# A change to a kernel

A Trainium2 kernel in raw Bass. Each change is traced through the code before it is run; then its result is given, and at the end why.

## The inputs

From the reference program:

~~~python
kernel_name = 'mk_flamingo_gated_d2_seqx_r8_c8ef26'
~~~

The reference program's inputs, by name, type and shape:

~~~text
x: float32 [64, 64, 128]
ctx_2048: float32 [64, 64, 256]
mask_BxS2_if0: int32 [64, 64]
g_xattn: float32 [2]
g_ffn: float32 [2]
L0_xattn_w_qkv: float32 [384, 128]
L0_xattn_w_proj: float32 [128, 128]
L0_xattn_b_proj: float32 [128]
L0_ffn_gate_w: float32 [128, 8]
L0_ffn_sh_gate: float32 [128, 256]
L0_ffn_sh_up: float32 [128, 256]
L0_ffn_sh_down: float32 [256, 128]
L0_ffn_rt_gate: float32 [8, 128, 256]
L0_ffn_rt_up: float32 [8, 128, 256]
L0_ffn_rt_down: float32 [8, 256, 128]
L1_xattn_W_in: float32 [128, 128]
L1_xattn_b_in: float32 [128]
L1_xattn_g_res: float32 [128]
L1_xattn_g_init: float32 [256]
L1_ffn_router_w: float32 [8, 128]
L1_ffn_router_b: float32 [8]
L1_ffn_expert_w: float32 [8, 128, 128]
L1_ffn_expert_b: float32 [8, 128]
~~~

## The kernel

This version passes the check below. Parts that the changes do not touch are left out, as marked.

~~~python
from contextlib import ExitStack
import numpy as np
import concourse.bass as bass
from concourse import mybir
F32 = mybir.dt.float32
F16 = mybir.dt.float16
BF16 = mybir.dt.bfloat16
I32 = mybir.dt.int32
U32 = mybir.dt.uint32
ALU = mybir.AluOpType
ACT = mybir.ActivationFunctionType
AX = mybir.AxisListType
ds = bass.ds
P = 128
CREDIT = 2
TURN = 4
EPS = 1e-5
class Tile:
    def __init__(self, n, turn=None, unroll=TURN):
        self.n, self.turn = n, turn
        self.t = n if turn is None else n + unroll * turn
        self.pair = n // 2 if turn is None else n // 2 + unroll // 2 * turn
        self.quad = n // 4 if turn is None else n // 4 + turn
        self.par, self.slot = n % 2, n % 4
    def cols(self, width):
        return ds(self.t * width, width)
    def done(self, per_tile=1, event=0):
        return (self.t + CREDIT) * per_tile + event + 1
    def freed(self, per_tile=1, event=0, back=None):
        back = CREDIT * per_tile if back is None else back
        return (self.t + CREDIT) * per_tile + event + 1 - back
    def quad_done(self, per_quad=1, event=0):
        return (self.quad + 1) * per_quad + event + 1
# ... lines 34 to 41 stand in the diff
        if lead:
            lead(s)
        peeled(s)
        if early:
            early(s)
    if before_loop:
        before_loop()
    with eng.Fori(0, (tiles - first) // unroll) as turn:
        for k in range(unroll):
            step(lambda lag: Tile(first + k - lag, turn, unroll))
    for s in range(tiles, tiles + depth):
        peeled(s)
        if drain:
            drain(s - tiles)
def walk_flat(tiles, depth, step):
    for s in range(tiles + depth):
        step(lambda lag: Tile(s - lag) if 0 <= s - lag < tiles else None)
def flamingo_gated_two_layers(nc, x, ctx_k, ctx_v_swapped, consts, gates, w_qkv, w_proj, b_proj, gate_w,
                              sh_gate_up, sh_down, rt_gate_up, rt_down, patch_mask, w_in, b_in, g_res, g_init,
                              router_w, router_b, expert_w, expert_b, out):
    NT = x.shape[1] // P
    D = P
    H, HD = 16, 8
    HG, G = 4, 4
    SEQ = 64
    E = 8
# ... lines 68 to 73 stand in the diff
    EARLY = NC // 2
    LAGS = 6
    REGION = NT * P + P
    SPARE = NS - NT
    DW = D + 1
    AHEAD = 3
    with ExitStack() as ctx:
        def sb(name, shape, dt=F32):
            return ctx.enter_context(nc.sbuf_tensor(name, shape, dt))
        def sem(name):
            return ctx.enter_context(nc.semaphore(name))
        X = sb("X", [P, NT * D])
        CK = sb("CK", [P, NT * D])
        CV = sb("CV", [P, NT * D])
        VALL = sb("VALL", [P, NT * DW])
        CW = [P, P, P, P, E, E, NS, 1, SEQ, TURN * E, HG]
        CO = [sum(CW[:i]) for i in range(len(CW))]
        cst = sb("cst", [P, sum(CW)])
        identf, upper, ones, decay, exp_no, exp_no8, tile_start, patch_no, place_no, regions, in_group = (
            cst[:, o:o + w] for o, w in zip(CO, CW))
        ident16 = sb("ident16", [P, P], F16)
        halfneg = sb("halfneg", [P, 1])
        epsc = sb("epsc", [P, 1])
        gate = sb("gate", [P, 4])
        tgate = sb("tgate", [P, 4])
        wqkv = sb("wqkv", [P, 3 * D])
        wproj = sb("wproj", [P, D])
        bproj = sb("bproj", [P, D])
        st = sb("st", [P, 2, 6])
        mv = sb("mv", [P, 2, 2])
# ... lines 104 to 135 left out
        before = sb("before", [P, 1, E], BF16)
# ... lines 137 to 146 left out
        tcmp = spare[:, 512:512 + NS * E].rearrange("p (s e) -> p s e", e=E)
        tjump = spare[:, 832:832 + NS * E].rearrange("p (s e) -> p s e", e=E)
        texpf = sb("texpf", [P, NS])
        texp = sb("texp", [P, NS // 4], I32)
        rowf = sb("rowf", [P, NS])
        rows_of = sb("rows_of", [P, NS], I32)
# ... lines 153 to 184 left out
        minus = sb("minus", [P, 2])
        halves = sb("halves", [P, 2])
        ve2 = sb("ve2", [P, 2])
        xr = sb("xr", [P, 2, D])
        xrT = sb("xrT", [P, 2, P])
        str_ = sb("str_", [P, 2, 6])
        rstdr = sb("rstdr", [P, NT])
        mv2 = sb("mv2", [P, 2, 2])
        xnT4 = sb("xnT4", [P, 4, P])
        hn, hnT = on, onT
        hp = sg
        dp = pexp[:, 0:2, :]
        late_sg = spare[:, 512:512 + 2 * 512].rearrange("p (i t) -> p i t", i=2)
        def shared_act(c, i):
            return pexp[:, 2 * (c % 2) + i, :] if c < EARLY else pexp[:, 2 + i, :]
        def shared_sg(c, i):
            return sg[:, i, :] if c < EARLY else late_sg[:, i, :]
        def gate_bank(c, i):
            return 2 * i if c < EARLY else 4
        def down_bank(c):
            return 4 + c % 2 if c < EARLY else 6
        pick = zeros[:, 0:2 * CT * P].rearrange("p (s t) -> p s t", s=2)
        plug = XNT[:, 0:NT * SEQ]
        DP = CV
        rbs = sb("rbs", [P, E], BF16)
        mx8 = sb("mx8", [P, 2, 8])
        ix8 = sb("ix8", [P, 2, 8], U32)
        picked = sb("picked", [P, 2, 2, E], F16)
        mask1 = sb("mask1", [P, 2, 3 * 32], F16)
        mask1T = sb("mask1T", [3 * 32, 2, P], BF16)
        z = vp.rearrange("p s b h c -> p s (b h c)").rearrange("p s (e t) -> p s e t", e=E)
        ROWS = E * REGION + SPARE * P
        sorted_x = nc.dram_tensor("sorted_x", (ROWS, DW), F32).ap()
        sorted_y = nc.dram_tensor("sorted_y", (NS * P, D), F32).ap()
        plugs = nc.dram_tensor("plugs", (NT * PAIRS, SEQ), F32).ap()
        PS = ctx.enter_context(nc.psum_tensor("PS", [P, 8, 512], F32))
        def parts(par, w, col, step, width):
            pitch = (H + 1) * 32
            flat = stack[:, par].rearrange("p w h c -> p (w h c)")[:, w * pitch:]
            if w == 2:
                return flat[:, 0:H * 32].rearrange("p (h c) -> p h c", c=32)[:, :, col:col + width]
            rows = flat[:, col:col + 2 * (pitch + step)].rearrange("p (w x) -> p w x", w=2)
            return rows[:, :, 0:H * 32].rearrange("p w (h c) -> p w h c", c=32)[:, :, :, 0:width]
        def twice_over(src):
            return src.unsqueeze(2).to_broadcast([P, H, 2, HD])
        def own_half(slot):
            return ktp[:, slot].rearrange("p (b x) -> p b x", b=2)[:, :, 0:G * P].rearrange("p b (g t) -> p b g t", g=G)[:, :, :, 0:SEQ]
        def ctx_half(slot):
            skewed = ktp[:, slot, SEQ:SEQ + 2 * 7 * SEQ].rearrange("p (b k t) -> p b k t", b=2, t=SEQ)
            return skewed[:, :, 0:7:2, :]
        def by_seq(bank):
            return bank.rearrange("p (g b t) -> p b g t", g=G, b=2)
        def bank16(b):
            return PS[:, b, :].bitcast(F16)
        TILE_CHUNKS = [(0, 2), (2, 8), (8, NT)]
        x_in = [sem(f"x_in{c}") for c in range(3)]
        ck_in = [sem(f"ck_in{c}") for c in range(3)]
        cv_in = [sem(f"cv_in{c}") for c in range(3)]
        consts_in = sem("consts_in")
        weights_in = sem("weights_in")
        weights_ready = sem("weights_ready")
        pool_consts = sem("pool_consts")
        gates_ready = sem("gates_ready")
        names = ("stats moments normed var_eps rstd_ready bias_added hi_ready v_kept lo_ready "
                 "ctx_hi v_half ctx_stacked xnT_done qkv_done xnT_kept qk_turned ctx_turned q_kept q_spread "
                 "k_kept ctx_kept scored maxed max_turned max_kept scored_t exped v_spread averaged "
                 "o_kept o_turned recip_ready o_normed on_turned on_kept projected x_updated")
        S = {n: sem("a_" + n) for n in names.split()}
# ... lines 253 to 280 left out
        stored = [sem(f"stored{c}") for c in range(4)]
# ... lines 282 to 297 left out
        def arrived(eng, sems, tile):
            if tile is not None and tile.turn is None:
                for c, (lo, _) in enumerate(TILE_CHUNKS):
# ... lines 301 to 310 left out
        def _(sp):
            sp.dma_start(X[:, 0:2 * D], x[:, 0:2 * D]).then_inc(x_in[0], 16)
            sp.dma_start(cst[:], consts).then_inc(consts_in, 16)
            sp.dma_start(CK[:, 0:2 * D], ctx_k[:, 0:2 * D]).then_inc(ck_in[0], 16)
            sp.dma_start(wqkv[:], w_qkv).then_inc(weights_in, 16)
            sp.dma_start(gate[:], gates).then_inc(consts_in, 16)
            sp.dma_start(pm_i[:], patch_mask).then_inc(mask_in, 16)
            sp.dma_start(wproj[:], w_proj).then_inc(weights_in, 16)
            sp.dma_start(bproj[:], b_proj).then_inc(weights_in, 16)
            sp.dma_start(gatew[:], gate_w).then_inc(weights_in, 16)
            for c in range(3):
                lo, hi = TILE_CHUNKS[c]
                if c:
                    sp.dma_start(X[:, lo * D:hi * D], x[:, lo * D:hi * D]).then_inc(x_in[c], 16)
                    sp.dma_start(CK[:, lo * D:hi * D], ctx_k[:, lo * D:hi * D]).then_inc(ck_in[c], 16)
                sp.dma_start(CV[:, lo * D:hi * D], ctx_v_swapped[:, lo * D:hi * D]).then_inc(cv_in[c], 16)
            for dst, src in ((shgu, sh_gate_up),):
                sp.dma_start(dst[:], src).then_inc(more_in, 16)
            def step(stage):
                a = stage(3)
                if a:
                    sp.wait_ge(S["max_kept"], a.done())
                    for hg in range(HG):
                        sp.dma_start(qbd[32 * hg + 24:32 * hg + 25, a.slot, :, hg, :],
                                     mT[HG * hg:HG * hg + G, a.par, :]).then_inc(shift_placed[a.par], 16)
            walk(sp, NT, LAGS, step)
            sp.wait_ge(tails_known, 1)
            for e in range(E):
                tail = sp.value_load(cnti[0:1, 0, e:e + 1], min_val=0, max_val=ROWS - P)
                sp.dma_start(sorted_x[ds(tail, P)], zeros[:, 0:DW]).then_inc(tails_zero, 16)
            sp.wait_ge(rows_known, 1)
            sp.wait_ge(spare_zero, 16)
            sp.wait_ge(tails_zero, 16 * E)
            sp.wait_ge(scattered, 16 * NT)
            def load_and_store(stage):
                l, d = stage(0), stage(7)
                if l:
                    if not (l.turn is None and l.n < 4):
                        sp.wait_ge(S["e_acted"], l.freed(back=4))
                    row = sp.value_load(rows_of[0:1, ds(l.t, 1)], min_val=0, max_val=ROWS - P)
                    sp.dma_start(xs[:, l.slot, :], sorted_x[ds(row, P)]).then_inc(xs_in[l.slot], 16)
# ... lines 352 to 358 stand in the diff
                    sp.wait_ge(S["l_out_ready"], o.done())
                    sp.dma_start(out[:, o.cols(D)], X[:, o.cols(D)]).then_inc(out_done, 16)
            walk(sp, NT, 12, store_out)
            sp.wait_ge(out_done, 16 * NT)
        @block.gpsimd
        def _(pool):
            credit(pool, ("rstd_ready", 1), ("var_eps", 1), ("bias_added", 1), ("v_spread", 1),
                   ("v_half", 1), ("r_copied", 1), ("r_var_eps", 1),
                   ("r_kept", 1))
            quad_credit(pool, ("k_score", 1), ("k_summed", 3))
            credit(pool, *((n, 1) for n in "l_x2 l_vars l_roots l_means l_shifts l_added".split()))
            pool.memset(halfneg[:], -0.5)
            pool.memset(epsc[:], EPS)
            pool.memset(two_eps[:, 0:1], EPS * EPS / (1 + EPS))
            pool.memset(two_eps[:, 1:2], EPS)
            pool.memset(minus[:], -1.0)
            pool.memset(halves[:], -0.5)
            pool.memset(b1[:], 0.0)
            pool.memset(stack[:], 0.0)
            pool.memset(vp[:], 1.0).then_inc(pool_consts, 1)
            pool.wait_ge(pool_consts, 1)
            pool.memset(stack[:, :, 1:3, 0:H, 24:25], 1.0)
            pool.memset(zeros[:], 0.0).then_inc(pool_consts, 1)
            pool.wait_ge(pool_consts, 2)
            late_loads = ((shd, sh_down), (rdn, rt_down), (w1, expert_w), (winT, w_in), (gres, g_res),
                          (rw1, router_w), (rb1, router_b), *((b1[32 * k:32 * k + E], expert_b) for k in range(3)),
                          *((ginit4[:, q * D:q * D + D], g_init) for q in range(CT)),
                          *((binB4[:, q * D:q * D + D], b_in) for q in range(CT)), (rgu, rt_gate_up))
            def step(stage):
                l, f, a, m, c, k, e, o = (stage(i) for i in (0, 1, 4, 7, 9, 13, 14, 16))
# ... lines 389 to 396 left out
                if a:
# ... lines 398 to 402 left out
                    for half in range(2):
                        if half:
# ... lines 405 to 407 left out
                        rows = slice(64 * half, 64 * half + 64)
                        pool.tensor_copy(vp[rows, a.par, half, :, 0:HD],
                                         XN2[rows, a.t, 0:D].rearrange("p (h d) -> p h d", h=H))
                        pool.tensor_copy(vp[rows, a.par, 1 - half, :, 0:HD],
                                         CV[rows, a.cols(D)].rearrange("p (h d) -> p h d", h=H))\
                            .then_inc(S["v_spread" if half else "v_half"], 1)
# ... lines 414 to 421 left out
                if f:
                    pool.wait_ge(S["normed"], f.done())
                    if f.turn is None and f.n == 0:
# ... lines 425 to 449 left out
                    for dst, src in late_loads[2 * l.n - 4:2 * l.n - 2]:
                        pool.dma_start(dst[:], src).then_inc(late_in, 16)
                    if l.n == 2:
                        pool.dma_start(sorted_x[E * REGION:ROWS].rearrange("(p r) d -> p (r d)", p=P), zeros[:])\
                            .then_inc(spare_zero, 16)
            walk_flat(NT, 16, step)
            pool.wait_ge(plug_step, 2)
            pool.dma_start(plugs, pm[:, 3, :]).then_inc(plug_out, 16)
            pool.wait_ge(plug_out, 16)
            pool.wait_ge(S["h_lifted"], Tile(EARLY - 1).done(2, 1))
            for q in range(PAIRS):
                rows = slice(SEQ * q, SEQ * q + SEQ)
                pool.dma_start(plug[rows].rearrange("p (t s) -> p t s", t=NT),
                               plugs.rearrange("(t q) s -> q t s", q=PAIRS)[q:q + 1].to_broadcast([SEQ, NT, SEQ]))\
                    .then_inc(plug_in, 16)
            pool.wait_ge(sq_summed, 2 * NC + 2)
            for q in range(PAIRS):
                pool.dma_start(ssv[SEQ * q:SEQ * q + SEQ, 1, :], ssv[SEQ * (1 - q):SEQ * (2 - q), 0, :])\
                    .then_inc(swap_in, 16)
            pool.wait_ge(swap_in, 32)
            pool.tensor_tensor(crms[:], ssk[:], ssv[:, 1, :], ALU.add).then_inc(crms_step, 1)
            pool.wait_ge(crms_step, 1)
            pool.tensor_scalar(crms[:], crms[:], 0.5 / D, EPS, ALU.mult, ALU.add).then_inc(crms_step, 1)
            pool.wait_ge(crms_step, 2)
            for part in (slice(0, 2 * CT), slice(2 * CT, NT)):
                columns = part.stop - part.start
                pool.tensor_tensor(crms[:, part], crms[:, part], halfneg[:].to_broadcast([P, columns]), ALU.pow)\
                    .then_inc(crms_step, 1)
            def gather(t):
                pool.indirect_dma_start(out=XN2[:, t, 0:D], out_offset=None, in_=sorted_y,
# ... lines 480 to 487 stand in the diff
                x, v, f, a = (stage(i) for i in (0, 2, 4, 6))
                if x:
                    if x.t + AHEAD < NT:
                        gather(x.t + AHEAD)
                    if x.slot == 0:
                        pool.wait_ge(S["h_added"], Tile(x.quad).done())
                    pool.wait_ge(y_in[x.slot], 16 * (x.quad + 1))
                    pool.tensor_tensor(X[:, x.cols(D)], X[:, x.cols(D)], XN2[:, x.t, 0:D], ALU.add)\
                        .then_inc(S["l_x2"], 1)
                if v or a:
                    turn = v.done() if v else a.done() + 4
                    both = slice(0 if v else 1, 2 if a else 1)
                    par = (v or a).par
                    if v:
                        pool.wait_ge(S["l_moments"], v.done())
                        pool.wait_ge(S["l_hn_ready"], v.freed())
                    if a:
                        pool.wait_ge(S["l_moments2"], a.done())
                        pool.wait_ge(S["l_normed"], a.freed())
                    pool.tensor_tensor(vv[:, par, both], mm[:, par, both, 1], two_eps[:, both], ALU.add)\
                        .then_inc(S["l_vars"], 1)
                    pool.tensor_tensor(nm[:, par, both], mm[:, par, both, 0], minus[:, both], ALU.mult)\
                        .then_inc(S["l_means"], 1)
                    pool.wait_ge(S["l_vars"], turn)
                    pool.tensor_tensor(roots[:, par, both], vv[:, par, both], halves[:, both], ALU.pow)\
                        .then_inc(S["l_roots"], 1)
                    pool.wait_ge(S["l_means"], turn)
                    pool.wait_ge(S["l_roots"], turn)
                    pool.tensor_tensor(shifts[:, par, both], nm[:, par, both], roots[:, par, both], ALU.mult)\
                        .then_inc(S["l_shifts"], 1)
                if f:
                    pool.wait_ge(S["l_hn_ready"], f.done())
                    if f.slot == 0:
                        pool.wait_ge(S["c_put"], Tile(f.quad).done())
# ... lines 522 to 525 left out
        def _(act):
# ... lines 527 to 544 left out
            def step(stage):
# ... lines 546 to 567 left out
                if w:
                    if not (w.turn is None and w.n < 2):
# ... lines 570 to 589 left out
                if l:
                    if l.turn is None and l.n == 0:
# ... lines 592 to 601 left out
            def shared_gate(c, i):
                act.wait_ge(S["h_lifted"], Tile(c).done(2, i))
                act.wait_ge(S["h_acted"], Tile(c).freed(2, i, back=2))
# ... lines 605 to 607 left out
            def gates_in_drain(k):
                if k == 5:
                    act.wait_ge(S["o_turned"], Tile(NT - 1).done())
                    shared_gate(0, 0)
                elif k == 6:
                    shared_gate(0, 1)
                    shared_gate(1, 0)
                elif k == 7:
                    shared_gate(1, 1)
                    act.wait_ge(late_in, 16 * 19)
                    scaled_by_gate(rdn[:, 0:512], 2)
                elif k == 8:
                    shared_gate(2, 0)
                    scaled_by_gate(rdn[:, 512:1024], 2)
                elif k == 9:
                    shared_gate(2, 1)
                    scaled_by_gate(rdn[:, 1024:1536], 2)
                elif k == 10:
                    shared_gate(3, 0)
                    scaled_by_gate(rdn[:, 1536:2048], 2)
                elif k == 11:
                    shared_gate(3, 1)
            walk(act, NT, 12, step, lambda: act.wait_ge(ck_in[2], 16), drain=gates_in_drain)
            act.wait_ge(S["h_acted"], Tile(EARLY - 1).done(2, 1))
            def sorted_step(stage):
                l, f, s, a = stage(0), stage(2), stage(3), stage(4)
                if s:
                    act.wait_ge(S["e_acted"], s.freed())
                    act.wait_ge(S["e_lifted"], s.done())
                    nc.scalar.activation(sg[:, s.par, 0:FF], PS[:, 2 + s.par, 0:FF], ACT.Silu,
                                         scale=xs[:, s.slot, D:DW]).then_inc(S["e_gated"], 1)
                if f:
                    act.wait_ge(S["e_lifted"], f.freed())
                    act.wait_ge(S["e_turned"], f.done())
                    nc.scalar.copy(xsT[:, f.par, :], PS[:, f.par, 0:P]).then_inc(S["e_turned_kept"], 1)
                if a:
                    act.wait_ge(S["e_down"], a.freed())
                    act.wait_ge(S["e_act_turned"], a.done())
                    nc.scalar.copy(act2T[:, a.par, :], PS[:, 4 + a.par, 0:FF]).then_inc(S["e_act_kept"], 1)
                if l and l.turn is not None and l.par == 0:
                    half = l.slot // 2
                    act.wait_ge(sq_summed, 2 * l.turn + half + 1)
                    nc.scalar.activation(squares[:, 2 * half + 1, :], (CK, CV)[half][:, ds(l.turn * (CT * D), CT * D)], ACT.Square)\
                        .then_inc(squared, 1)
# ... lines 652 to 663 stand in the diff
                for q in range(CT):
                    t = CT * c + q
                    last = nc.scalar.activation(hp[:, l.par, q * D:q * D + D], CK[:, t * D:t * D + D], ACT.Copy,
                                                scale=crms[:, t:t + 1])
                last.then_inc(S["c_hp_ready"], 1)
            def filling(s):
                if s + 1 < NC:
                    patches(s + 1)
                if s < NC:
                    shared_gate(EARLY + s // 2, s % 2)
            patches(0)
            def last_step(stage):
                l, f, n, b, m = (stage(i) for i in (3, 4, 7, 8, 10))
                if l:
                    act.wait_ge(S["l_hnT_done"], l.freed())
                    act.wait_ge(S["l_shifts"], l.done())
                    nc.scalar.activation(hn[:, l.par, :], X[:, l.cols(D)], ACT.Identity,
                                         bias=shifts[:, l.par, 0:1], scale=roots[:, l.par, 0:1]).then_inc(S["l_hn_ready"], 1)
                if n:
                    act.wait_ge(S["l_xnT_done"], n.freed())
                    act.wait_ge(S["l_shifts"], n.done() + 4)
                    nc.scalar.activation(xn[:, n.par, :], X[:, n.cols(D)], ACT.Identity, bias=shifts[:, n.par, 1:2],
                                         scale=roots[:, n.par, 1:2]).then_inc(S["l_normed"], 1)
                if f:
                    act.wait_ge(S["l_mixed"], f.freed())
                    act.wait_ge(S["l_hnT_done"], f.done())
                    nc.scalar.copy(hnT[:, f.par, :], PS[:, 0, 0:P]).then_inc(S["l_hnT_kept"], 1)
                if b:
                    if not (b.turn is None and b.n < 2):
                        act.wait_ge(S["l_masked"], b.freed(back=4))
# ... lines 694 to 699 left out
            walk(act, NT, 12, last_step, early=filling)
        @block.vector
        def _(dve):
# ... lines 703 to 706 left out
            credit(dve, ("h_acted", 2), ("h_added", 1), ("e_acted", 1), ("e_kept", 1),
# ... lines 708 to 763 left out
            def step(stage):
# ... lines 765 to 781 left out
                if l and l.turn is None and l.n == 6:
# ... lines 783 to 835 left out
            def shared_product(c, i):
                if i == 0:
                    dve.wait_ge(S["h_down"], Tile(c).freed(back=2 if c < EARLY else 1))
                dve.wait_ge(S["h_gated"], Tile(c).done(2, i))
                dve.tensor_tensor(shared_act(c, i), PS[:, gate_bank(c, i) + 1, :], shared_sg(c, i), ALU.mult)\
                    .then_inc(S["h_acted"], 1)
            def shared_add(c):
                dve.wait_ge(S["h_down"], Tile(c).done())
                xc = X[:, c * CT * D:(c + 1) * CT * D]
                dve.tensor_tensor(xc, PS[:, down_bank(c), :], xc, ALU.add).then_inc(S["h_added"], 1)
            def products_in_drain(k):
# ... lines 847 to 849 left out
                elif k == 5:
                    dve.wait_ge(S["averaged"], Tile(NT - 1).done(4, 3))
                    shared_product(0, 0)
                elif k == 6:
                    shared_product(0, 1)
                elif k == 7:
# ... lines 856 to 858 left out
                elif k == 8:
                    shared_product(2, 0)
                elif k == 9:
                    shared_product(2, 1)
                    shared_add(1)
                elif k == 10:
                    shared_product(3, 0)
                elif k == 11:
                    shared_product(3, 1)
                    shared_add(2)
            walk(dve, NT, 13, step, lambda: dve.wait_ge(x_in[2], 16), drain=products_in_drain)
# ... lines 870 to 883 left out
            then(dve.tensor_tensor(tcmp[:], tile_start.unsqueeze(2).to_broadcast([P, NS, E]),
                                   cnt[:, 2, :].unsqueeze(1).to_broadcast([P, NS, E]), ALU.is_ge))
            then(dve.tensor_tensor(tjump[:], tcmp[:], cnt[:, 3, :].unsqueeze(1).to_broadcast([P, NS, E]), ALU.mult))
# ... lines 887 to 908 left out
                    .then_inc(ends_here, 1)
            def any_of_half(w, seen):
                dve.wait_ge(ends_here, seen)
                into = pcmp[:, :, 0:w] if w > 1 else pm[:, 1, :].unsqueeze(2)
                dve.tensor_tensor(into, pcmp[:, :, 0:w], pcmp[:, :, w:2 * w], ALU.max).then_inc(ends_here, 1)
            def boundaries():
                dve.wait_ge(ends_here, 10)
                dve.tensor_tensor_scan(pm[:, 2, :], onesf[0:SEQ, 0:SEQ], pm[:, 1, :], -1.0, ALU.mult, ALU.add)\
                    .then_inc(plug_step, 1)
                dve.wait_ge(plug_step, 1)
                dve.tensor_scalar(pm[:, 3, :], pm[:, 2, :], 0.0, float(SEQ - 1), ALU.max, ALU.min).then_inc(plug_step, 1)
            def split_router_bias():
                dve.memset(rbs[:], 0.0).then_inc(bias_ready, 1)
                dve.tensor_scalar(rb1[:], rb1[:], 1.0 / 32, None, ALU.mult).then_inc(bias_ready, 1)
                dve.wait_ge(bias_ready, 2)
                dve.tensor_copy(rbs[0:32], rb1[0:32]).then_inc(bias_ready, 1)
                for rows, had in ((slice(32, 64), 3), (slice(64, 96), 6)):
                    dve.tensor_copy(rbs[rows], rb1[rows]).then_inc(bias_ready, 1)
                    dve.wait_ge(bias_ready, had + 1)
                    dve.tensor_tensor(rb1[rows], rb1[rows], rbs[rows], ALU.subtract).then_inc(bias_ready, 1)
                    dve.wait_ge(bias_ready, had + 2)
                    dve.tensor_copy(rbs[rows], rb1[rows]).then_inc(bias_ready, 1)
                rows = slice(64, 96)
                dve.wait_ge(bias_ready, 9)
                dve.tensor_tensor(rb1[rows], rb1[rows], rbs[rows], ALU.subtract).then_inc(bias_ready, 1)
                dve.wait_ge(bias_ready, 10)
                dve.tensor_copy(rbs[rows], rb1[rows]).then_inc(bias_ready, 1)
            def plugs_early(s):
                if s < 4:
                    all_pairs(s)
# ... lines 939 to 953 stand in the diff
                    dve.tensor_copy(b1s[:], b1[:]).then_inc(bias_ready, 1)
                    dve.tensor_scalar(winT[:], winT[:], gres[:], tgate[:, 1:2], ALU.mult, ALU.mult)\
                        .then_inc(bias_ready, 1)
                    mid, low = slice(32, 64), slice(64, 96)
                    dve.wait_ge(bias_ready, 15)
                    dve.tensor_tensor(b1[:], b1[:], b1s[:], ALU.subtract).then_inc(bias_ready, 1)
                    dve.wait_ge(bias_ready, 16)
                    dve.tensor_copy(b1s[mid], b1[mid]).then_inc(bias_ready, 1)
                    dve.tensor_copy(b1s[low], b1[low]).then_inc(bias_ready, 1)
                    dve.wait_ge(bias_ready, 18)
                    dve.tensor_tensor(b1[low], b1[low], b1s[low], ALU.subtract).then_inc(bias_ready, 1)
                    dve.wait_ge(bias_ready, 19)
                    dve.tensor_copy(b1s[low], b1[low]).then_inc(bias_ready, 1)
            def sorted_step(stage):
                l, s, d = stage(0), stage(3), stage(6)
                if d:
                    dve.wait_ge(S["e_down"], d.done())
                    if not (d.turn is None and d.n < 4):
                        dve.wait_ge(stored[d.slot], 16 * d.quad)
                    dve.tensor_copy(YS[:, d.slot, :], PS[:, 6 + d.par, 0:D]).then_inc(S["e_kept"], 1)
                if s:
                    dve.wait_ge(S["e_act_turned"], s.freed())
                    dve.wait_ge(S["e_gated"], s.done())
                    dve.scalar_tensor_tensor(out=hact[:, s.par, 0, 0:FF], in0=PS[:, 2 + s.par, FF:2 * FF],
                                             scalar=xs[:, s.slot, D:DW], in1=sg[:, s.par, 0:FF],
                                             op0=ALU.mult, op1=ALU.mult).then_inc(S["e_acted"], 1)
                if l and l.turn is not None and l.par == 1:
                    half = l.slot // 2
                    dve.wait_ge(squared, 2 * l.turn + half + 1)
# ... lines 983 to 989 stand in the diff
                    dve.wait_ge(plug_in, 32)
                    dve.wait_ge(spare_zero, 16)
                    dve.wait_ge(tails_zero, 16 * E)
                dve.wait_ge(S["c_placed"], l.freed())
                for q in range(PAIRS):
                    rows = slice(SEQ * q, SEQ * q + SEQ)
                    last = dve.tensor_scalar(
                        pick[rows, l.par, :].rearrange("p (t s) -> p t s", t=CT)[:, :, SEQ * q:SEQ * q + SEQ],
                        plug[rows, c * CT * SEQ:(c + 1) * CT * SEQ].rearrange("p (t s) -> p t s", t=CT),
                        patch_no[rows], None, ALU.is_equal)
                last.then_inc(S["c_picked"], 1)
            def depooled(c):
# ... lines 1002 to 1008 stand in the diff
            def put_down(c):
                dve.wait_ge(S["c_placed"], Tile(c).done())
                dve.tensor_tensor(DP[:, c * CT * D:(c + 1) * CT * D], PS[:, 3, :], binB4[:], ALU.add)\
# ... lines 1012 to 1018 stand in the diff
                if s < NC:
                    depooled(s)
                    pick_plugs(s)
                if s % 2 == 0 and 2 <= s <= NC:
                    shared_add(EARLY + s // 2 - 1)
            def last_step(stage):
                w, a, r, m, o = (stage(i) for i in (1, 6, 9, 10, 12))
                if w:
                    dve.wait_ge(S["l_x2"], w.done())
                    dve.bn_stats(st[:, w.par, :], X[:, w.cols(D)]).then_inc(S["l_stats"], 1)
                if a:
                    dve.wait_ge(S["l_added"], a.done())
                    dve.wait_ge(S["l_mixed"], a.done())
                    dve.tensor_tensor(X[:, a.cols(D)], PS[:, 1, 0:D], X[:, a.cols(D)], ALU.add).then_inc(S["l_x3"], 1)
                if w:
                    dve.wait_ge(S["l_shifts"], w.freed())
                    dve.wait_ge(S["l_stats"], w.done())
                    dve.nop(nofuse=True)
                    dve.bn_aggr(mm[:, w.par, 0, :], st[:, w.par, :]).then_inc(S["l_moments"], 1)
                if a:
                    dve.wait_ge(S["l_x3"], a.done())
                    dve.nop(nofuse=True)
                    dve.bn_stats(str_[:, a.par, :], X[:, a.cols(D)]).then_inc(S["l_stats2"], 1)
                if r:
                    dve.wait_ge(S["l_routed"], r.done())
                    dve.nop(nofuse=True)
                    dve.max(mx8[:, r.par, :], PS[:, 3, 0:E]).then_inc(S["l_choice"], 1)
                if a:
                    dve.wait_ge(S["l_shifts"], a.freed() + 4)
# ... lines 1048 to 1078 left out
            walk(dve, NT, 12, last_step, early=filling)
        @block.tensor
        def _(pe):
# ... lines 1082 to 1085 left out
            credit(pe, *((n, 1) for n in ("h_down e_turned e_act_turned e_lifted e_down c_depooled c_placed l_hnT_done "
# ... lines 1087 to 1129 left out
            def shared_lift(c, i):
                if (c, i) == (0, 0):
                    pe.wait_ge(more_in, 16)
                    pe.wait_ge(S["maxed"], Tile(NT - 1).done(4, 3))
                    pe.wait_ge(S["exped"], Tile(NT - 1).done(4, 3))
                pe.wait_ge(S["r_xnT_kept"], Tile(CT * c + CT - 1).done())
                back = 2 if c < EARLY else 1
                pe.wait_ge(S["h_acted"], Tile(c).freed(2, i, back=back))
# ... lines 1138 to 1142 left out
            def shared_down(c):
                if c == 0:
                    pe.wait_ge(shd_ready, 1)
                    pe.wait_ge(S["v_kept"], Tile(NT - 1).done())
                    pe.wait_ge(S["lo_ready"], Tile(NT - 1).done())
                if c == 1:
                    pe.wait_ge(S["o_normed"], Tile(NT - 1).done())
                pe.wait_ge(S["h_acted"], Tile(c).done(2, 1))
                pe.wait_ge(S["h_added"], Tile(c).freed(back=2 if c < EARLY else 1))
# ... lines 1152 to 1157 left out
            def shared_in_drain(k):
# ... lines 1159 to 1161 left out
                elif k == 6:
                    shared_down(0)
                    shared_lift(1, 1)
                elif k == 7:
                    shared_lift(2, 0)
                    shared_down(1)
                elif k == 8:
                    shared_lift(2, 1)
                elif k == 9:
                    shared_lift(3, 0)
                elif k == 10:
                    shared_down(2)
                    shared_lift(3, 1)
                elif k == 12:
# ... lines 1176 to 1183 left out
            def step(stage):
# ... lines 1185 to 1210 left out
                if m and m.turn is None and m.n == NT - 1:
                    shared_lift(1, 0)
                if ro and ro.turn is None and ro.n == NT - 1:
# ... lines 1214 to 1283 left out
            walk(pe, NT, 13, step, drain=shared_in_drain)
# ... lines 1285 to 1288 left out
            pe.wait_ge(S["h_added"], Tile(EARLY - 1).done())
            def sorted_step(stage):
                f, s, a, b = (stage(i) for i in range(2, 6))
                if s:
                    e_lift = pe.snap(expert_of[s.slot], min_val=0, max_val=E - 1)
                    pe.wait_ge(S["e_acted"], s.freed())
                    pe.wait_ge(S["e_turned_kept"], s.done())
                    nc.tensor.matmul(PS[:, 2 + s.par, :], xsT[:, s.par, :], rgu[:, ds(e_lift * (2 * FF), 2 * FF)],
                                     start=True, stop=True).then_inc(S["e_lifted"], 1)
                if f:
                    pe.wait_ge(S["e_turned_kept"], f.freed())
                    pe.wait_ge(xs_in[f.slot], 16 * (f.quad + 1))
                    nc.tensor.transpose(PS[:, f.par, 0:P], xs[:, f.slot, 0:D], identf).then_inc(S["e_turned"], 1)
                if b:
                    e_down = pe.snap(expert_of[b.slot], min_val=0, max_val=E - 1)
                    pe.wait_ge(S["e_kept"], b.freed())
                    pe.wait_ge(S["e_act_kept"], b.done())
                    for i in range(2):
                        last = nc.tensor.matmul(PS[:, 6 + b.par, 0:D], act2T[:, b.par, i * P:i * P + P],
                                                rdn[:, ds(e_down * FF + i * D, D)], start=(i == 0), stop=(i == 1))
                    last.then_inc(S["e_down"], 1)
                if f:
                    if f.slot == 0:
                        pe.reg_mov(four_experts, pe.value_load(texp[0:1, ds(f.quad, 1)],
                                                               min_val=0, max_val=E ** 4 - 1))
                    four = pe.snap(four_experts, min_val=0, max_val=E ** 4 - 1)
                    pe.reg_mov(expert_of[f.slot], four // E ** f.slot % E)
                if a:
                    pe.wait_ge(S["e_act_kept"], a.freed())
                    pe.wait_ge(S["e_acted"], a.done())
                    for i in range(2):
# ... lines 1320 to 1327 stand in the diff
                pe.wait_ge(S["c_hp_ready"], f.done())
                nc.tensor.matmul(PS[:, 7, :], decay, hp[:, f.par, :], start=True, stop=True).then_inc(S["c_depooled"], 1)
            def place_patches(c):
                l = Tile(c)
                pe.wait_ge(S["c_put"], l.freed(back=1))
                pe.wait_ge(S["c_dp_kept"], l.done())
                pe.wait_ge(S["c_picked"], l.done())
                for q in range(CT):
                    at = slice(q * P, q * P + P)
                    last = nc.tensor.matmul(PS[:, 3, at], pick[:, l.par, at], dp[:, l.par, at], start=True, stop=True)
                last.then_inc(S["c_placed"], 1)
            def filling(s):
                if 1 <= s <= NC:
                    place_patches(s - 1)
                if s < NC:
                    depool(s)
                if s % 2 == 0 and 2 <= s <= NC:
                    shared_down(EARLY + s // 2 - 1)
                if s < NC:
                    shared_lift(EARLY + s // 2, s % 2)
                if s == NC + 1:
                    pe.wait_ge(S["c_put"], Tile(NC - 1).done())
                    pe.wait_ge(S["h_added"], Tile(NC - 1).done())
            pe.wait_ge(bias_ready, 20)
            pe.wait_ge(late_ready, 8)
            def last_step(stage):
                f, s, b, r, m, y = (stage(i) for i in (4, 5, 8, 9, 10, 11))
                if r:
                    pe.wait_ge(S["l_choice"], r.freed(4, 1, back=4))
                    pe.wait_ge(S["l_xnT_kept"], r.done())
# ... lines 1358 to 1397 left out
            walk(pe, NT, 12, last_step, lead=filling)
# ... lines 1399 to 1411 left out
def kernel(**inputs):
# ... lines 1413 to 1449 left out
    args = [nc.dram_tensor(k, v.shape, _mybir.dt.from_np(v.dtype), kind="ExternalInput").ap() for k, v in arrays.items()]
    args.append(nc.dram_tensor("out_dram", (128, nt * 128), _mybir.dt.float32, kind="ExternalOutput").ap())
# ... lines 1452 to 1454 left out
~~~

## The check

Each version is built for the chip and then run in the instruction-level simulator with its race detector on. The run must end, and the outputs must be finite and agree with the reference within bounds. A version can fail by a data race, a semaphore race, a deadlock, NaN or inf, wrong values, a read of memory that it has not written, or a refusal by the build. The simulator fills memory that was never written with NaN and refuses most reads of bytes that still belong to an earlier tile.

## Change 1, to the kernel above

~~~diff
--- before.py
+++ after.py
@@ -34,8 +34,8 @@
     def quad_freed(self, per_quad=1, event=0):
         return self.quad * per_quad + event + 1
 def walk(eng, tiles, depth, step, before_loop=None, unroll=TURN, lead=None, early=None, drain=None):
-    first = -(-depth // unroll) * unroll
-    assert tiles % unroll == 0 and tiles > first
+    first = depth + (tiles - depth) % unroll
+    assert tiles > first
     def peeled(s):
         step(lambda lag: Tile(s - lag) if 0 <= s - lag < tiles else None)
     for s in range(first):
@@ -68,6 +68,7 @@
     FF = 256
     PAIRS = P // SEQ
     NS = (NT * P + E * (P - 1)) // P
+    STEPS = NS
     NS += -NS % TURN
     CT = 4
     NC = NT // CT
@@ -352,7 +353,7 @@
                 if d:
                     sp.wait_ge(S["e_kept"], d.done())
                     sp.dma_start(sorted_y[ds(d.t * P, P)], YS[:, d.slot, :]).then_inc(stored[d.slot], 16)
-            walk(sp, NS, 7, load_and_store)
+            walk(sp, STEPS, 7, load_and_store)
             def store_out(stage):
                 o = stage(12)
                 if o:
@@ -480,8 +481,8 @@
                                         in_offset=bass.IndirectOffsetOnAxis(ap=places[:, t:t + 1], axis=0))\
                     .then_inc(y_in[t % 4], 16)
             pool.wait_ge(places_known, 1)
-            for done in stored:
-                pool.wait_ge(done, 16 * (NS // 4))
+            for k, done in enumerate(stored):
+                pool.wait_ge(done, 16 * len(range(k, STEPS, 4)))
             for t in range(AHEAD):
                 gather(t)
             def last_step(stage):
@@ -652,12 +653,12 @@
             def gated_early(s):
                 if s < 4:
                     scaled_by_gate(*((ginit4[:], 1), (binB4[:], 1), (w1[:, 0:512], 3), (w1[:, 512:1024], 3))[s])
-            walk(act, NS, 7, sorted_step, early=gated_early)
+            walk(act, STEPS, 7, sorted_step, early=gated_early)
             def patches(c):
                 l = Tile(c)
                 if c == 0:
                     act.wait_ge(crms_step, 3)
-                    act.wait_ge(S["e_acted"], Tile(NS - 1).done())
+                    act.wait_ge(S["e_acted"], Tile(STEPS - 1).done())
                 if c == 2:
                     act.wait_ge(crms_step, 4)
                 act.wait_ge(S["c_depooled"], l.freed())
@@ -939,15 +940,14 @@
                 elif s == 4:
                     any_of_half(32, 4)
                     any_of_half(16, 5)
+                    any_of_half(8, 6)
                 elif s == 5:
-                    any_of_half(8, 6)
                     any_of_half(4, 7)
                     any_of_half(2, 8)
                     any_of_half(1, 9)
+                    boundaries()
                 elif s == 6:
-                    boundaries()
                     split_router_bias()
-                elif s == 7:
                     dve.tensor_scalar(b1[:], b1[:], tgate[0:3 * 32, 3:4], None, ALU.mult).then_inc(bias_ready, 1)
                     dve.tensor_scalar(gres[:], gres[:], (1 + EPS) ** -0.5, None, ALU.mult).then_inc(bias_ready, 1)
                     dve.wait_ge(bias_ready, 13)
@@ -983,7 +983,7 @@
                     into = ssk[:, ds(l.turn * CT, CT)] if half == 0 else ssv[:, 0, ds(l.turn * CT, CT)]
                     dve.tensor_reduce(into, squares[:, 2 * half + 1, :].rearrange("p (t d) -> p t d", t=CT), AX.X, ALU.add)\
                         .then_inc(sq_summed, 1)
-            walk(dve, NS, 7, sorted_step, early=plugs_early)
+            walk(dve, STEPS, 7, sorted_step, early=plugs_early)
             def pick_plugs(c):
                 l = Tile(c)
                 if c == 0:
@@ -1002,7 +1002,7 @@
                 f = Tile(c)
                 if c == 0:
                     dve.wait_ge(late_ready, 6)
-                    dve.wait_ge(S["e_act_turned"], Tile(NS - 1).done())
+                    dve.wait_ge(S["e_act_turned"], Tile(STEPS - 1).done())
                 dve.wait_ge(S["c_placed"], f.freed())
                 dve.wait_ge(S["c_depooled"], f.done())
                 dve.tensor_tensor(dp[:, f.par, :], PS[:, 7, :], ginit4[:], ALU.mult).then_inc(S["c_dp_kept"], 1)
@@ -1012,7 +1012,7 @@
                     .then_inc(S["c_put"], 1)
             def filling(s):
                 if s == 0:
-                    dve.wait_ge(S["e_down"], Tile(NS - 1).done())
+                    dve.wait_ge(S["e_down"], Tile(STEPS - 1).done())
                 if 1 <= s <= NC:
                     shared_product(EARLY + (s - 1) // 2, (s - 1) % 2)
                     put_down(s - 1)
@@ -1320,8 +1320,8 @@
                         last = nc.tensor.transpose(PS[:, 4 + a.par, i * P:i * P + P],
                                                    hact[:, a.par, 0, i * P:i * P + P], identf)
                     last.then_inc(S["e_act_turned"], 1)
-            walk(pe, NS, 7, sorted_step)
-            pe.wait_ge(S["e_kept"], Tile(NS - 1).done())
+            walk(pe, STEPS, 7, sorted_step)
+            pe.wait_ge(S["e_kept"], Tile(STEPS - 1).done())
             def depool(c):
                 f = Tile(c)
                 pe.wait_ge(S["c_dp_kept"], f.freed(back=1))
~~~

### Trace

1. The diff, hunk by hunk.
 - `walk`: `first` becomes `depth + (tiles - depth) % unroll`, and the divisibility assert goes.
 - Sizes: `STEPS = NS` is taken before `NS` is rounded up to a multiple of 4.
 - SP: `load_and_store` walks `STEPS` (touches `xs`, `xs_in`, `sorted_y`, `stored`).
 - Pool: the waits on `stored[k]` become `16 * len(range(k, STEPS, 4))`.
 - ACT: `sorted_step` walks `STEPS`; the `e_acted` wait in `patches` uses `STEPS - 1`.
 - DVE: `plugs_early` moves `any_of_half(8, 6)` to s=4 and `boundaries()` to s=5, and merges s=7 into s=6 (`ends_here`, `plug_step`, `bias_ready`).
 - DVE: the walk uses `STEPS`; the waits on `e_act_turned` and `e_down` use `STEPS - 1`.
 - PE: `sorted_step` walks `STEPS`; the `e_kept` wait uses `STEPS - 1`.

2. Sizes. The drain code uses chunks 0 to 3 as the early ones, so `EARLY` is 4, `NC` 8 and `NT` 32. Then `NS = (4096 + 8*127)//128 = 39`, rounded to 40. The gap 832 − 512 = 320 = 40·8 between `tcmp` and `tjump` agrees. So `STEPS` = 39.

3. Does the new `first` alter the other walks? With 32 tiles: depth 6 gives 6 + 26%4 = 8 (old 8); depth 12 gives 12 + 20%4 = 12 (old 12); depth 13 gives 13 + 19%4 = 16 (old 16). They are the same. For the sorted walk, the old value was 8 with (40−8)/4 = 8 turns; the new value is 7 + 32%4 = 7 with (39−7)/4 = 8 turns. Steps 0..6 are peeled, 7..38 looped, 39..45 drained.

4. Tile arithmetic at the odd start. In the loop `stage(0)` has n = 7, 8, 9, 10, so slots 3, 0, 1, 2, and `quad = n//4 + turn` gives 1, 2, 2, 2 at turn 0. That is t//4 for t = 7..10, and it stays right in later turns because each adds 4 to t. Slots and parities remain true to the tile number.

5. Are 39 tiles enough? Eight experts each waste at most 127 rows, so the tiles in use are at most floor(5112/128) = 39. `stored[0..2]` take 10 stores each and `stored[3]` takes 9 (tiles 3..35), equal to `len(range(k, 39, 4))`. The Pool waits are met exactly.

6. `plugs_early` is called for s in 0..6 only, since `first` is 7; the old s=7 body therefore had to move, and it did. `any_of_half` waits for 4, 5, 6, 7, 8, 9 in order, and `boundaries` waits for 10, which the call `any_of_half(1, 9)` supplies. In `split_router_bias` the increments reach 11; the two `tensor_scalar` on `b1` and `gres` make 13, and `wait_ge(bias_ready, 13)` follows. Both the order and the counts hold.

7. The side work in the loop depends on `l.turn`, `l.par` and `l.slot`, so the shifted start matters there. ACT: `if l and l.turn is not None and l.par == 0`, `half = l.slot // 2`, wait `sq_summed >= 2 * l.turn + half + 1`, then a Square with `.then_inc(squared, 1)`. DVE: `l.par == 1`, wait `squared >= 2 * l.turn + half + 1`, then a reduce with `.then_inc(sq_summed, 1)`.
 - Old order, n = 8, 9, 10, 11: ACT half 0 at k=0, DVE half 0 at k=1, ACT half 1 at k=2, DVE half 1 at k=3.
 - New order, n = 7, 8, 9, 10: DVE half 1 at k=0 (slot 3), ACT half 0 at k=1 (slot 0), DVE half 0 at k=2 (slot 1), ACT half 1 at k=3 (slot 2).

8. Turn 0 by hand. DVE at step 7 waits for `squared >= 0 + 1 + 1 = 2`. ACT gives `squared` 1 at step 8 and 2 only at the end of step 10. The Pool wait `2 * NC + 2` = 18 against 16 reduces shows `sq_summed` starting at 2, so ACT's own waits (1 and 2) do not block. The printed increments of `squared` are these alone, and a head start on it would have let the passing kernel reduce before the Square wrote.

9. Question: can ACT run ahead to the end of step 10 while DVE sits in step 7? Before its `l` block, ACT step 10 does `s = stage(3)` = tile 7: `act.wait_ge(S["e_acted"], s.freed())`, which is 7 + 2 + 1 − 2 = 8. DVE starts `e_acted` with its credit of 2 from `credit(dve, ... ("e_acted", 1) ...)` and adds one per tile.
 By step 7 DVE has issued `s = stage(3)` for tiles 0..4, the last in step 7 ahead of the `l` block. `e_acted` thus reaches 2 + 5 = 7. Tile 5 would be acted in DVE step 8, behind the blocked wait.

10. Checking ACT's earlier steps: step 9 handles tile 6 and needs `e_acted` 7, which is met. Step 10 needs 8 and stops. Step 10 also has `a = stage(4)` = tile 6, which needs `e_act_turned` for tile 6 and hence DVE's act of tile 6; that wait cannot be met either.
 So DVE waits for `squared` 2 from ACT step 10, and ACT step 10 waits for `e_acted` 8 from DVE step 8. The Trainium skill's tensor-engine page calls the ACT and DVE queues strict FIFO, so neither engine can reach past its wait. The cycle is closed.

11. Can another engine break it? `e_acted` is incremented by DVE's `scalar_tensor_tensor` and `squared` by ACT's Square; apart from the starting credit of `e_acted`, already counted, no other printed line raises either. PE and SP only run until they starve. The cycle does not depend on timing.

12. The remaining places. The `STEPS - 1` waits (tile 38, `done()` = 41) match the counts of a 39-tile walk with credit 2, but they are not reached. Had the cycle not formed, the swapped halves would also have crossed the `squares` pairing of each reduce with its Square. In turn 0 the half-1 reduce waits for both Squares, and in turn 1 ACT's half-0 wait of 3 could be met by the half-1 reduce. That is a lesser and later matter.

13. Weighing. The tile count, the store counts and the early work hold. The change of parity at the loop start puts DVE's consumer ahead of ACT's producer by three steps, while the `e_acted` credit allows ACT only two tiles of lead. That stall is certain in the first loop turn, on every schedule, so the forecast is a deadlock between DVE and ACT.

Verdict before the run: it deadlocks (chance of passing: 4 in 100).

### Result

The version deadlocked.

~~~text
DeadlockException: Deadlock detected!
simulate(): machine quiescent with 6 timeline(s) still parked — deadlock:
  Core 0: DVE waits for ACT, ACT waits for PE, PE waits for DVE.
  The program has branches, so an instruction said to be still to come may never run.
  Core 0: DVE is stuck at I-10266 (FusedRegOps, just before kernel.py:984): squared (Sem212) is 1 and must be >= 2. ACT I-3240 (Activation, kernel.py:651) adds 1 on each pass of its loop, and ACT is stuck in that loop at I-3251; 1 more instruction would add to it.
  Core 0: ACT is stuck at I-3251 (TensorCopy, kernel.py:647): e_act_turned (Sem200) is 7 and must be >= 8. PE I-9011 (Matmult, kernel.py:1320) adds 1 on each pass of its loop, and PE is stuck in that loop at I-9076; 7 more instructions would add to it.
  Core 0: PE is stuck at I-9076 (EventSemaphore, just before kernel.py:1307): e_kept (Sem203) is 4 and must be >= 5. DVE I-5034 (TensorCopy, kernel.py:973) adds 1 on each pass of its loop, and DVE is stuck in that loop at I-10266; 9 more instructions would add to it.
  Core 0: SP is stuck at I-10198 (FusedRegOps, just before kernel.py:351): e_acted (Sem199) is 7 and must be >= 8. DVE I-5041 (TensorScalarPtr, kernel.py:977) adds 1 on each pass of its loop, and DVE is stuck in that loop at I-10266; 6 more instructions would add to it.
  Core 0: PL is stuck at I-1628 (DMACopy, kernel.py:468): sq_summed (Sem213) is 2 and must be >= 18. DVE I-5047 (TensorReduce, kernel.py:984) would add 1, but comes 1 instruction after I-10266, where DVE is stuck; 1 more instruction would add to it.
~~~

## Trying a fix

Steps 7 and 8 found it: DVE awaits `squared` 2 while ACT has given 1. ACT stops at `e_act_turned` 8 (tile 5), through PE's `e_kept` 5, before step 10's `e_acted` wait. A repair can restore loop order: ACT, DVE for half 0, then for half 1.

~~~diff
--- before.py
+++ after.py
@@ -646,6 +646,6 @@
                     act.wait_ge(S["e_act_turned"], a.done())
                     nc.scalar.copy(act2T[:, a.par, :], PS[:, 4 + a.par, 0:FF]).then_inc(S["e_act_kept"], 1)
-                if l and l.turn is not None and l.par == 0:
-                    half = l.slot // 2
+                if l and l.turn is not None and l.par == 1:
+                    half = (l.slot + 1) % TURN // 2
                     act.wait_ge(sq_summed, 2 * l.turn + half + 1)
                     nc.scalar.activation(squares[:, 2 * half + 1, :], (CK, CV)[half][:, ds(l.turn * (CT * D), CT * D)], ACT.Square)\
@@ -978,6 +978,6 @@
                                              scalar=xs[:, s.slot, D:DW], in1=sg[:, s.par, 0:FF],
                                              op0=ALU.mult, op1=ALU.mult).then_inc(S["e_acted"], 1)
-                if l and l.turn is not None and l.par == 1:
-                    half = l.slot // 2
+                if l and l.turn is not None and l.par == 0:
+                    half = (l.slot + 1) % TURN // 2
                     dve.wait_ge(squared, 2 * l.turn + half + 1)
                     into = ssk[:, ds(l.turn * CT, CT)] if half == 0 else ssv[:, 0, ds(l.turn * CT, CT)]
~~~

Slots 3, 0, 1, 2 now give ACT half 0, DVE half 0, ACT half 1, DVE half 1. In turn 0 the Squares come in steps 7 and 9 and the reduces in 8 and 10, and eight turns still bring `sq_summed` to 18. The risks are the start one step earlier, should the left-out definition of `squares` share memory with earlier work, and left-out lines that count on 40 tiles. Both look small, so a pass is likely. Chance of passing: 87 in 100.

The patched version passed the check.

The pass confirms that the restored order removes the cycle, and that the 39-tile walk, its counts and the left-out lines hold in the simulator; the patched version was not run on a chip. The patch cures the fault, adds no wait and gives up nothing of the change. `(l.slot + 1) % TURN` fits only a loop that starts at slot 3: another `STEPS` could bring the slip back, where a place taken from the loop's `k` would not.

## Why change 1 failed

The rule comes from the code: a block that picks its half from `l.par` and `l.slot` depends on the slot at which the unrolled loop starts. Before the change `first` was rounded up to a multiple of `unroll`, so the loop began at slot 0 and each Square came one step ahead of its reduce.

A chip would hang too: the circle consists of the program's own semaphore waits, the ACT and DVE queues are strict FIFO, and PE's matmuls keep program order.

The trace in hindsight. The forecast of a deadlock was right. Steps 7 and 8 decided it: the swapped halves and DVE's wait in step 7.

Step 10 is false in "Step 10 needs 8 and stops": ACT stops one step earlier, at tile 5's copy in step 9. Its "ACT step 10 waits for `e_acted` 8 from DVE step 8" misplaces the stop in the same way.

Step 11's "PE and SP only run until they starve" is false for PE, which is a link of the reported cycle. Step 13's "a deadlock between DVE and ACT" leaves PE out in the same way, and the lead that stopped ACT was bounded through `e_kept` and `e_act_turned`, not by the `e_acted` credit it names.

The later mispairing of Squares and reduces in step 12 was not reached by the run; the patched version restores the order and does not have it.

To carry over. When a change moves the first step of an unrolled loop, rerun by hand each block keyed on the tile's parity or slot on every engine that runs one. Check that, while the consumer stands at its wait, the producer can still reach the step that the wait counts; how far it can run ahead is set by all the other semaphores, those that pass through a third engine included.
